# A change to a kernel

A Trainium2 kernel in raw Bass. Each change is traced through the code before it is run; then its result is given, and at the end why.

## The inputs

From the reference program:

~~~python
kernel_name = 'mk_vit_tower_cls_d1_tok_img768_r4_720362'
~~~

The reference program's inputs, by name, type and shape:

~~~text
x: float32 [16, 3, 96, 96]
cls_tok: float32 [1, 1, 192]
L0_tok_W_emb: float32 [768, 192]
L0_tok_b_emb: float32 [192]
L0_tok_pos_embedding: float32 [1, 37, 192]
L0_tok_cls_token: float32 [1, 1, 192]
L0_attn_qkv_w: float32 [576, 192]
L0_attn_out_w: float32 [192, 192]
L0_attn_anchor_q: float32 [1, 12, 192]
L0_attn_w_local: float32 []
L0_attn_w_stride: float32 []
L0_attn_w_global: float32 []
L0_ffn_Wg: float32 [192, 8]
L0_ffn_W1: float32 [8, 192, 768]
L0_ffn_b1: float32 [8, 768]
L0_ffn_W2: float32 [8, 768, 192]
L0_ffn_b2: float32 [8, 192]
~~~

## The kernel

This version passes the check below. Parts that the changes do not touch are left out, as marked.

~~~python
from contextlib import ExitStack
import numpy as np
import concourse.bass as bass
from concourse import mybir
F32 = mybir.dt.float32
F32R = mybir.dt.float32r
I32 = mybir.dt.int32
U32 = mybir.dt.uint32
ALU = mybir.AluOpType
ACT = mybir.ActivationFunctionType
AX = mybir.AxisListType
IMAGES = 16
# ... lines 13 to 19 left out
GROUPS = -(-IMAGES // PER)
# ... lines 21 to 33 left out
TOP = 2
SLOTS = 128
REGION = -(-TOK // SLOTS)
EXTRA = (TOP * TOK - 1) // SLOTS
# ... lines 38 to 45 left out
ROW = WIDE + 2
DIRECT = GROUPS - 3
# ... lines 48 to 121 left out
def build(nc, x, cls_tok, w_emb, b_emb, pos_emb, cls0, qkv_w, out_w, anchor_q, w_loc, w_str, w_glo,
# ... lines 123 to 126 left out
    with ExitStack() as ctx:
# ... lines 128 to 131 left out
        def sem(name):
            return ctx.enter_context(nc.semaphore(name))
        psum = ctx.enter_context(nc.psum_tensor("ps", [128, 8, 512], F32))
        ps = [psum[:, i, :] for i in range(8)]
# ... lines 136 to 145 left out
        row = sb("row", [GTOK, GROUPS, TOP, ROW])
# ... lines 147 to 158 left out
        sel = sb("sel", [GTOK, GROUPS, TOP, E])
        both = sb("both", [GTOK, GROUPS, E])
        run = sb("run", [GTOK, GROUPS + 1, E])
        pick = sb("pick", [GTOK, TOP, E])
        index = sb("index", [GTOK, GROUPS, TOP], U32)
# ... lines 164 to 233 left out
        hid = sb("hid", [SLOTS, DF])
        hidT = sb("hidT", [128, FCH, SLOTS])
        ys = sb("ys", [SLOTS, NY, D])
        token = sb("token", [SLOTS, TOK])
        which = sb("which", [SLOTS, SPREAD])
        hot = sb("hot", [SLOTS, SPREAD, TOK])
        before_last = h
        final = first
        def const(name):
            p, n = CONSTS[name]
            return cst[:p, OFF[name]:OFF[name] + n]
        ident = const("ident")
        blk = const("blk")
        ablk = const("ablk")
        parity = const("parity")
        band = const("band")
        vmask = const("vmask")
        tri = const("tri")
        strided = const("strided")
        before = const("before")
        ident_in = sem("ident_in")
        consts_in = sem("consts_in")
        x_in = [sem(f"x_in{c}") for c in range(CH)]
        wemb_in = sem("wemb_in")
        qkvw_in = sem("qkvw_in")
        outw_in = sem("outw_in")
        pos_in = sem("pos_in")
        anc_in = sem("anc_in")
        wv_in = sem("wv_in")
        wg_in = sem("wg_in")
        w1_in = sem("w1_in")
        b1_in = sem("b1_in")
        bias_out = sem("bias_out")
        bias_in = sem("bias_in")
        dup_in = [sem(f"dup_in{i}") for i in range(len(REPEATS))]
        w2_in = sem("w2_in")
# ... lines 270 to 275 stand in the diff
        added = sem("added")
        xs_in = [sem(f"xs_in{i}") for i in range(NS)]
        out_done = sem("out_done")
        pe_patch_turned = sem("pe_patch_turned")
        pe_base = sem("pe_base")
        pe_weights_turned = sem("pe_weights_turned")
        pe_embedded = sem("pe_embedded")
        pe_xhat_turned = sem("pe_xhat_turned")
        pe_qk = sem("pe_qk")
        pe_v = sem("pe_v")
        pe_key_sums = sem("pe_key_sums")
        pe_keys_turned = sem("pe_keys_turned")
        pe_queries_turned = sem("pe_queries_turned")
        pe_on_anchors = sem("pe_on_anchors")
        pe_keys_values = sem("pe_keys_values")
        pe_scores = sem("pe_scores")
        pe_from_anchors = sem("pe_from_anchors")
        pe_heads = sem("pe_heads")
        pe_projected = sem("pe_projected")
        pe_x2_turned = sem("pe_x2_turned")
        pe_logits = sem("pe_logits")
        pe_places = sem("pe_places")
        pe_counts = sem("pe_counts")
        pe_combine_turned = sem("pe_combine_turned")
        pe_out_bias = sem("pe_out_bias")
        pe_tile_turned = sem("pe_tile_turned")
        pe_hidden = sem("pe_hidden")
        pe_hidden_turned = sem("pe_hidden_turned")
        pe_answers = sem("pe_answers")
        pe_spread = sem("pe_spread")
        dv = sem("dv")
        dv_row_ones = sem("dv_row_ones")
        dv_eps = sem("dv_eps")
        dv_posb_zero = sem("dv_posb_zero")
        dv_class_zero = sem("dv_class_zero")
        dv_one = sem("dv_one")
# ... lines 312 to 397 left out
        def place_bank(g):
            return {DIRECT - 1: ps[2], GROUPS - 1: ps[7]}.get(g, ps[4])
# ... lines 400 to 416 left out
        def _(sp):
# ... lines 418 to 424 left out
            sp.wait_ge(dv_posb_zero, 1)
            sp.dma_start(posa[0:1, :], cls_tok.rearrange("a b d -> (a b) d")).then_inc(pos_in, 16)
            sp.dma_start(posa[1:SEQ, :], pos_emb[0]).then_inc(pos_in, 16)
            sp.dma_start(posb[1:2, :], cls0.rearrange("a b d -> (a b) d")).then_inc(pos_in, 16)
            sp.dma_start(posb[2:SEQ, :], b_emb.partition_broadcast(SEQ - 2)).then_inc(pos_in, 16)
            sp.dma_start(qkvw[:], qkv_w.rearrange("(r p) c -> p r c", p=HALF)).then_inc(qkvw_in, 16)
            sp.dma_start(outw[:], out_w.rearrange("(r p) c -> p r c", p=HALF)).then_inc(outw_in, 16)
            sp.dma_start(wgs[:], wg.rearrange("(i p) e -> p i e", p=HALF)).then_inc(wg_in, 16)
            sp.dma_start(b2s[:], b2).then_inc(wg_in, 16)
            sp.wait_ge(x_in[CH - 1], 16 * GRID)
            sp.wait_ge(wemb_in, 16)
            sp.dma_start(b1s[:], b1).then_inc(b1_in, 16)
            sp.dma_start(w1s[TAIL:END, :, 1, :], b1.partition_broadcast(END - TAIL)).then_inc(b1_in, 16)
            for e in range(0, E, 2):
                sp.dma_start(w1s[:, e:e + 2, 0], w1[e:e + 2, 0:HEAD].rearrange("e p f -> p e f")).then_inc(w1_in, 16)
                sp.dma_start(w1s[0:TAIL, e:e + 2, 1], w1[e:e + 2, HEAD:D].rearrange("e p f -> p e f")).then_inc(w1_in, 16)
            sp.wait_ge(gp_blank, 1)
            sp.dma_start(sent.rearrange("r p c -> p r c"),
                         blank[:].unsqueeze(1).broadcast_to([SLOTS, EMPTY + 1, ROW])).then_inc(sent_blank, 16)
            sp.dma_start(sums[TOK:], blank[:, 0:D]).then_inc(sums_in, 16)
            def load_w2(e):
                sp.dma_start(w2s[:, e], w2[e].rearrange("(k p) c -> p k c", p=128)).then_inc(w2_in if e < AHEAD else w2_late, 16)
            for e in range(AHEAD):
                load_w2(e)
            sp.wait_ge(gp_bias_split, 2)
            sp.wait_ge(b1_in, 32)
            sp.dma_start(halves[0], b1hi[:].bitcast(F32)).then_inc(bias_out, 16)
            sp.dma_start(halves[1], b1lo[:].bitcast(F32)).then_inc(bias_out, 16)
            sp.wait_ge(bias_out, 32)
            sp.dma_start(w1s[TAIL:TAIL + 1, :, 1, :], halves[0:1]).then_inc(bias_in, 16)
            sp.dma_start(w1s[BIAS_LO:END, :, 1, :], halves[1:2]).then_inc(bias_in, 16)
            attention_over(sp)
            sp.dma_start(token[:], consts[:, LOADED:]).then_inc(token_in, 16)
            def repeat_high(e):
                sp.wait_ge(ac_w1_high, e + 1)
                batch = [e in b for b in REPEATS].index(True)
# ... lines 461 to 467 stand in the diff
                else:
                    place_of = sp.value_load(tab[0:1, 1, j - E:j - E + 1], min_val=0, max_val=EMPTY)
                    source = sent[bass.ds(place_of, 1)].rearrange("r p c -> (r p) c")
                sp.dma_start(xs[:, j % NS, :], source).then_inc(xs_in[j % NS], 16)
            for j in range(3):
                load_tile(j)
            for e in REPEATS[1]:
                repeat_high(e)
            for j in range(3, NS):
                load_tile(j)
            for e in range(AHEAD, E):
                load_w2(e)
            for g in range(GROUPS):
                t0, n, _ = group(g)
                sp.wait_ge(dv_first, g + 1)
                sp.dma_start(sums[t0:t0 + n, :], first[0:n, g, :]).then_inc(sums_in, 16)
            for e in REPEATS[2]:
                repeat_high(e)
            sp.wait_ge(dv_tab, 1)
            for j in range(NS, TILES):
                sp.wait_ge(pe_tile_turned, j - NS + 1)
                sp.wait_ge(added, 16 * (j - NS + 1))
                load_tile(j)
            sp.wait_ge(added, 16 * (TILES - SPREAD))
            sp.dma_start(before_last[:, 0:BLOCKS - 1],
                         sums[0:128 * (BLOCKS - 1)].rearrange("(b p) c -> p b c", p=128)).then_inc(last_in, 16)
            sp.dma_start(before_last[0:TOK - 128 * (BLOCKS - 1), BLOCKS - 1], sums[128 * (BLOCKS - 1):TOK]).then_inc(last_in, 16)
            for b in range(0, BLOCKS, 2):
                store_block(sp, b)
            sp.wait_ge(out_done, 16 * BLOCKS)
        @block.tensor
        def _(pe):
            def hold_clock(bank, count):
                for _ in range(count):
                    pe.matmul(bank[:, 0:128], ones[:, 0:128], ones[:, 0:128], start=True, stop=True)
            pe.wait_ge(dv_one, 1)
            hold_clock(ps[4], WARM)
# ... lines 505 to 533 left out
            for k in range(KCH):
                turn_patches(k)
                if k == 1:
                    hold_clock(ps[4], 10)
                if k >= 2:
                    first_parts(k - 2)
                if k == 3:
                    hold_clock(ps[4], 4)
# ... lines 542 to 591 left out
            hold_clock(ps[1], 2)
            xhat_turn(0)
            hold_clock(ps[1], 2)
# ... lines 595 to 668 left out
            def turn_queries(g):
# ... lines 670 to 678 left out
                if g == 0:
                    pe.wait_ge(ac_keys_turned, 2)
                    hold_clock(ps[3], 3)
# ... lines 682 to 741 left out
            def x2_turn(g):
# ... lines 743 to 749 left out
                for i in range(2):
                    last = pe.transpose(x2_bank(g)[0:HALF, i * GTOK:i * GTOK + n],
                                        row[0:n, g, 0, i * HALF:(i + 1) * HALF], ident[0:n, 0:n])
# ... lines 753 to 760 left out
            def places(g):
                t0, n, _ = group(g)
                pe.wait_ge(dv_both, 2 * g + 1)
                if g == GROUPS - 1:
                    pe.wait_ge(ac_heads, GROUPS)
                elif g == DIRECT - 1:
                    pe.wait_ge(ac_strided_queries, GROUPS)
                else:
                    pe.wait_ge(dv_windows, 2 * min(g + 4, GROUPS))
                    if g >= 1:
                        pe.wait_ge(dv_places, g)
                pe.matmul(place_bank(g)[0:n, 0:E], before[0:n, 0:n], both[0:n, g, :], start=True, stop=False)
                pe.matmul(place_bank(g)[0:n, 0:E], ones[0:GTOK, 0:n], run[:, g, :], start=False, stop=True).then_inc(pe_places, 1)
            def turn_combine(gs):
                pe.wait_ge(dv_combine, gs[-1] + 1)
                if gs[0] == 0:
                    pe.wait_ge(dv_windows, 2 * GROUPS)
                else:
                    pe.wait_ge(ac_combine_turned, 1)
                for g in gs:
                    n = group(g)[1]
                    last = pe.transpose(ps[5][0:E, (g - gs[0]) * GTOK:(g - gs[0]) * GTOK + n], comb[0:n, g, :], ident[0:n, 0:n])
                last.then_inc(pe_combine_turned, 1)
            def output_biases(gs):
                pe.wait_ge(ac_combine_turned, 1 if gs[0] == 0 else 2)
                if gs[0] == 0:
                    pe.wait_ge(dv_logits, GROUPS)
                pe.wait_ge(dv_places, GROUPS)
                for g in gs:
                    t0, n, _ = group(g)
                    pe.matmul(ps[(6, 7, 4)[g // 2]][0:n, (g % 2) * 256:(g % 2) * 256 + D], cT[:, t0:t0 + n], b2s[:],
                              start=True, stop=True).then_inc(pe_out_bias, 1)
            for t in range(GROUPS + 5):
                if t == 3:
                    pe.wait_ge(wg_in, 32)
                if GROUPS < t <= GROUPS + 2:
                    hold_clock(ps[3], 2)
# ... lines 798 to 805 stand in the diff
                    key_sums(t - 1)
                    turn_keys(t - 1)
                if 1 <= t < 4:
                    xhat_turn(t + 1)
                if t == GROUPS + 2:
                    pe.wait_ge(ac_keys_turned, GROUPS)
                    hold_clock(ps[3], 4)
                if 0 <= t - 4 < GROUPS:
                    outputs(t - 4, 0)
                if t == GROUPS + 3:
                    places(DIRECT)
                if t == GROUPS + 1:
                    hold_clock(ps[3], 2)
                if t == 3:
                    pe.wait_ge(ac_keys_turned, 3)
                    hold_clock(ps[3], 4)
                if 0 <= t - 3 < GROUPS:
                    scores(t - 3, 0)
                if 0 <= t - 2 < GROUPS:
                    turn_queries(t - 2)
                if t == 3:
                    xhat_turn(5)
                if 0 <= t - 4 < GROUPS:
                    outputs(t - 4, 1)
                if t == GROUPS:
                    pe.wait_ge(ac_keys_turned, GROUPS)
                if GROUPS <= t < GROUPS + 3:
                    hold_clock(ps[3], 2)
                if t == GROUPS + 3:
# ... lines 835 to 847 stand in the diff
                    hold_clock(ps[3], 6)
                if 0 <= t - 3 < GROUPS:
# ... lines 850 to 856 stand in the diff
                if 0 <= t - 4 < GROUPS - 1:
# ... lines 858 to 865 stand in the diff
                    project_qkv(t)
                if t == 0:
                    turn_anchors()
                    xhat_turn(1)
                    embed(2)
                    embed(3)
            hold_clock(ps[3], 3)
            places(GROUPS - 1)
            pe.wait_ge(dv_both, 2 * GROUPS)
            pe.matmul(ps[0][0:1, 0:E], ones[0:GTOK, 0:1], run[:, GROUPS, :], start=True, stop=True).then_inc(pe_counts, 1)
            hold_clock(ps[3], 3)
            turn_combine(range(4))
            hold_clock(ps[3], 3)
            output_biases(range(4))
# ... lines 880 to 887 stand in the diff
                    pe.wait_ge(dv_x_low, j - 1)
                pe.transpose(ps[j % 2][:, 0:SLOTS], xs[:, j % NS, 0:HEAD], ident)
                pe.transpose(ps[j % 2][:, SLOTS:2 * SLOTS],
                             xs[:, j % NS, HEAD:WIDE],
                             ident).then_inc(pe_tile_turned, 1)
            def of_expert(weights, expert):
                return weights[:, bass.ds(expert, 1)].rearrange("p e f -> p (e f)")
            def hidden(j, expert):
                pe.wait_ge(ac_x_high, j + 1)
                pe.wait_ge(dv_x_low, j + 1)
                for c in range(2):
                    if j >= 1:
                        pe.wait_ge(dv_hidden if c else ac_hidden, j)
                    cols = slice(c * PASS, (c + 1) * PASS)
                    products = ((xhi[:, j % 2, 0, :], w1hi[:, :, 0, cols]),
                                (xlo[:, j % 2, :], w1hi[:, :, 0, cols]),
                                (xhi[:, j % 2, 0, :], w1lo[:, :, 0, cols]),
                                (xhi[:, j % 2, 1, :], w1hi[:, :, 1, cols]),
                                (xend[:, j % 2, :], w1lo[0:END, :, 1, cols]))
                    for n, (xx, ww) in enumerate(products):
                        last = pe.matmul(ps[2 + c][:, 0:PASS], xx, of_expert(ww, expert),
                                         start=(n == 0), stop=(n == len(products) - 1))
                    last.then_inc(pe_hidden, 1)
            def turn_hidden(j):
                if j >= 1:
                    pe.wait_ge(ac_hidden_turned, j)
                    pe.wait_ge(dv_hidden_turned, j)
                for c in range(2):
                    pe.wait_ge(dv_hidden if c else ac_hidden, j + 1)
                    for k in range(3):
                        last = pe.transpose(ps[4 + c][:, k * 128:(k + 1) * 128],
                                            hid[:, (3 * c + k) * 128:(3 * c + k + 1) * 128], ident)
                    last.then_inc(pe_hidden_turned, 1)
            def answers(j, expert):
                if j >= 2:
                    pe.wait_ge(ac_answers, j - 1)
                pe.wait_ge(ac_hidden_turned, j + 1)
                pe.wait_ge(dv_hidden_turned, j + 1)
                for k in range(FCH):
                    last = pe.matmul(ps[6 + j % 2][:, 0:D], hidT[:, k, :],
                                     of_expert(w2s[:, :, k, :], expert),
                                     start=(k == 0), stop=(k == FCH - 1))
                last.then_inc(pe_answers, 1)
            def spread(j):
                s = j - (TILES - SPREAD)
                pe.wait_ge(ac_answers, j + 1)
                pe.wait_ge(dv_hot, s + 1)
                for b, bank in enumerate(SPREAD_BANKS):
                    n = min(128, TOK - 128 * b)
                    ins = pe.matmul(ps[bank][0:n, 0:D], hot[:, s, 128 * b:128 * b + n], ys[:, j % NY, :],
                                    start=(s == 0), stop=(s == SPREAD - 1))
                    if s == SPREAD - 1:
                        ins.then_inc(pe_spread, 1)
# ... lines 941 to 946 stand in the diff
            for j in range(TILES + 1):
                if j < E:
                    pe.wait_ge(ac_w1_high, j + 1)
                    pe.wait_ge(dv_w1_low, j + 1)
                    for batch, repeated in enumerate(REPEATS):
                        if j == repeated[0]:
                            pe.wait_ge(dup_in[batch], 16 * len(repeated))
                    experts[j] = pe.value_load(own[0:1, j:j + 1], min_val=0, max_val=E - 1)
                elif j < TILES:
                    if j == E:
                        pe.wait_ge(dv_tab, 1)
                    experts[j] = pe.value_load(tab[0:1, 0, j - E:j - E + 1], min_val=0, max_val=E - 1)
                if j < TILES:
                    hidden(j, experts[j])
                if j == 1:
                    pe.wait_ge(w2_in, 16 * AHEAD)
                if j == AHEAD + 1:
                    pe.wait_ge(w2_late, 16 * (E - AHEAD))
                if j >= 1:
                    answers(j - 1, experts[j - 1])
                if j + 2 < TILES:
                    turn_tokens(j + 2)
                if j == 0:
                    pe.wait_ge(dv_first, GROUPS)
                if j < TILES:
                    turn_hidden(j)
                if j == TILES - 1:
                    spread(TILES - SPREAD)
            spread(TILES - 1)
        @block.vector
        def _(ve):
            links = [0]
            def link(ins):
                links[0] += 1
                ins.then_inc(dv, 1)
                ve.wait_ge(dv, links[0])
# ... lines 983 to 1099 left out
            def route(g, found):
# ... lines 1101 to 1104 left out
                if g >= DIRECT:
# ... lines 1106 to 1109 left out
                link(ve.tensor_tensor(sel[0:n, g], topi[0:n, g, 0:TOP].unsqueeze(2).broadcast_to([n, TOP, E]),
                                      const("order")[0:n, :].unsqueeze(1).broadcast_to([n, TOP, E]), ALU.is_equal))
# ... lines 1112 to 1115 left out
            def route_kept(g):
                route(g, logit[0:group(g)[1], g, :])
# ... lines 1118 to 1120 left out
            def shares(g):
# ... lines 1122 to 1124 left out
                link(ve.reciprocal(row[0:n, g, 0, WIDE:WIDE + 1], share[0:n, g, 1:2]))
                ve.wait_ge(gp_row, g + 1)
                link(ve.tensor_tensor(row[0:n, g, 1, WIDE:WIDE + 1], row[0:n, g, 0, WIDE:WIDE + 1], share[0:n, g, 0:1], ALU.mult))
            def send(g, placed):
                n = group(g)[1]
                choose = ve.tensor_tensor(pick[0:n], sel[0:n, g], placed.unsqueeze(1).broadcast_to([n, TOP, E]), ALU.mult)
                if g >= DIRECT - 1:
                    choose.then_inc(dv_places, 1)
                    ve.wait_ge(dv_places, g + 1)
                else:
                    link(choose)
                with nc.allow_low_precision(reason="row numbers: whole, one term of each sum is not zero"):
                    ve.tensor_reduce(index[0:n, g, :], pick[0:n], AX.X, ALU.add).then_inc(dv_row, 1)
            def send_kept(g):
                send(g, slot[0:group(g)[1], g, :])
            def send_direct(g):
                ve.wait_ge(pe_places, g + 1)
                send(g, place_bank(g)[0:group(g)[1], 0:E])
            def combine(g):
                n = group(g)[1]
                link(ve.tensor_scalar(part[0:n], sel[0:n, g, 0, :], row[0:n, g, 0, WIDE:WIDE + 1], None, ALU.mult))
                ve.scalar_tensor_tensor(comb[0:n, g, :], sel[0:n, g, 1, :], row[0:n, g, 1, WIDE:WIDE + 1], part[0:n],
                                        ALU.mult, ALU.add).then_inc(dv_combine, 1)
                ve.wait_ge(dv_combine, g + 1)
            ve.wait_ge(gp_route_zero, 3)
            ve.wait_ge(consts_in, 16)
            ve.wait_ge(gp_ktok_one, 1)
            patches_over(ve)
            for t in range(GROUPS + 5):
                if t == 1:
                    ve.wait_ge(ac_anchor_sum, 1)
                if t == 2:
                    blend_masks()
                if t == 3:
                    turning_over(ve)
                    embedding_over(ve)
                if 0 <= t - 3 < GROUPS:
                    own_blocks(t - 3)
                    over_anchors(t - 3)
                if 0 <= t - 1 < GROUPS:
# ... lines 1165 to 1171 stand in the diff
                    send_direct(DIRECT - 1)
                if 0 <= t - 3 < GROUPS:
                    windows(t - 3, 1)
                if t == GROUPS + 1:
                    shares(0)
                    send_kept(0)
                    combine(0)
                if t == GROUPS + 2:
                    route_direct(DIRECT)
                if t == GROUPS + 3:
# ... lines 1182 to 1189 stand in the diff
                if 0 <= t - 5 < DIRECT:
                    take_logits(t - 5)
                if 0 <= t - 6 < DIRECT - 1:
                    take_places(t - 6)
                if t == GROUPS + 1:
# ... lines 1195 to 1201 stand in the diff
                    embedded(t + 3)
                if t == 0:
                    blend()
                    embedded(2)
                if t == 0:
                    embedded(3)
            shares(GROUPS - 2)
            send_direct(GROUPS - 2)
# ... lines 1210 to 1217 stand in the diff
            for r in (TAIL, BIAS_LO):
                link(ve.tensor_copy(xend[r:r + 1], ones[r:r + 1, 0:2].unsqueeze(2).broadcast_to([1, 2, SLOTS])))
            def weights_low(e):
                ve.wait_ge(ac_w1_high, e + 1)
                ve.tensor_tensor(w1lo[:, e, 0], w1s[:, e, 0], w1hi[:, e, 0].bitcast(F32), ALU.subtract)
                ve.tensor_tensor(w1lo[0:TAIL, e, 1], w1s[0:TAIL, e, 1], w1hi[0:TAIL, e, 1].bitcast(F32),
                                 ALU.subtract).then_inc(dv_w1_low, 1)
            ve.wait_ge(pe_counts, 1)
            ve.tensor_copy(counts[:], ps[0][0:1, 0:E]).then_inc(dv_count, 1)
            ve.wait_ge(dv_count, 1)
            weights_low(0)
            weights_low(1)
            count, start, end, rest = (tiles[:, k, :] for k in range(4))
            link(ve.tensor_tensor(full[:], counts[:].unsqueeze(2).broadcast_to([1, E, REGION - 1]),
                                  const("full").rearrange("p (e r) -> p e r", e=E), ALU.is_gt))
            link(ve.tensor_reduce(count, full[:], AX.X, ALU.add))
            link(ve.tensor_tensor(ge[:, 0, 0:E, :], count.unsqueeze(1).broadcast_to([1, E, E]),
                                  tri[0:1].rearrange("p (a b) -> p a b", a=E), ALU.mult))
            link(ve.tensor_reduce(start, ge[:, 0, 0:E, :], AX.X, ALU.add))
            link(ve.tensor_tensor(end, start, count, ALU.add))
            link(ve.tensor_scalar(rest, count, -1.0, float(REGION), ALU.mult, ALU.add))
            number = const("tile").rearrange("p (j e) -> p j e", e=E)
            link(ve.tensor_tensor(ge[:, 0], number, end.unsqueeze(1).broadcast_to([1, EXTRA, E]), ALU.is_ge))
            link(ve.tensor_tensor(ge[:, 1], ge[:, 0], rest.unsqueeze(1).broadcast_to([1, EXTRA, E]), ALU.mult))
            link(ve.tensor_reduce(tabf[:], ge[:], AX.X, ALU.add))
            link(ve.tensor_tensor(tabf[:, 1, :], tabf[:, 1, :], number[:, :, 0], ALU.add))
            link(ve.tensor_scalar(tabf[:, 0, :], tabf[:, 0, :], float(E - 1), None, ALU.min))
            link(ve.tensor_scalar(tabf[:, 1, :], tabf[:, 1, :], 1.0, float(EMPTY), ALU.add, ALU.min))
            ve.tensor_copy(tab[:], tabf[:]).then_inc(dv_tab, 1)
            def tokens_low(j):
                ve.wait_ge(ac_x_high, j + 1)
                if j >= 2:
                    ve.wait_ge(pe_hidden, 2 * (j - 1))
                ve.tensor_tensor(xlo[:, j % 2, :], ps[j % 2][:, 0:SLOTS], xhi[:, j % 2, 0].bitcast(F32), ALU.subtract)
                ve.tensor_tensor(xhi[TAIL:128, j % 2, 1, :], ps[j % 2][TAIL:128, SLOTS:2 * SLOTS],
                                 xhi[TAIL:128, j % 2, 1].bitcast(F32), ALU.subtract).then_inc(dv_x_low, 1)
# ... lines 1254 to 1288 left out
        def _(ac):
# ... lines 1290 to 1309 left out
            def root(g, layer):
# ... lines 1311 to 1321 left out
                dst, done = (xn[0:n, g, :], ac_xhat) if layer == 0 else (row[0:n, g, 0, 0:D], ac_x2)
# ... lines 1323 to 1348 left out
            def heads_out(g):
                t0, n, _ = group(g)
                ac.wait_ge(pe_heads, g + 1)
                if g >= 2:
                    ac.wait_ge(pe_projected, g - 1)
                ac.activation(oT[:, g % 2, :, 0:n],
                              ps[7][0:HALF, 0:2 * GTOK].rearrange("p (i t) -> p i t", i=2)[:, :, 0:n], ACT.Copy).then_inc(ac_heads, 1)
# ... lines 1356 to 1368 left out
                if g >= 2:
                    ac.wait_ge(pe_on_anchors, g - 1)
                ac.activation(qgT[:, g % 2, :, 0:n],
                              ps[1][0:HALF, 0:2 * GTOK].rearrange("p (i t) -> p i t", i=2)[:, :, 0:n], ACT.Copy).then_inc(ac_global_queries, 1)
            def weight(g):
                t0, n, _ = group(g)
                ac.wait_ge(dv_top, g + 1)
                ac.activation(share[0:n, g, 0:1], top[0:n, g, 0:1], ACT.Exp, bias=top[0:n, g, 1:2],
                              scale=-1.0).then_inc(ac_weight_exp, 1)
            def x2_out(g):
                t0, n, _ = group(g)
                ac.wait_ge(pe_x2_turned, g + 1)
                if g >= 2:
                    ac.wait_ge(pe_logits, g - 1)
                ac.activation(x2T[:, g % 2, :, 0:n],
                              x2_bank(g)[0:HALF, 0:2 * GTOK].rearrange("p (i t) -> p i t", i=2)[:, :, 0:n],
                              ACT.Copy).then_inc(ac_x2_turned, 1)
            patches_over(ac)
            def combine_out(c):
                lo, hi = 4 * c * GTOK, (4 * GTOK, TOK)[c]
                ac.wait_ge(pe_combine_turned, c + 1)
                ac.activation(cT[:, lo:hi], ps[5][0:E, 0:hi - lo], ACT.Copy).then_inc(ac_combine_turned, 1)
            def weights_high(e):
                ac.activation(w1hi[:, e, 0], w1s[:, e, 0], ACT.Copy)
                ac.activation(w1hi[0:TAIL, e, 1], w1s[0:TAIL, e, 1], ACT.Copy).then_inc(ac_w1_high, 1)
            for t in range(GROUPS + 5):
                if 0 <= t - 1 < GROUPS:
                    t0, n, imgs = group(t - 1)
                    ac.wait_ge(pe_keys_turned, t)
                    if t - 1 >= 3:
                        ac.wait_ge(pe_scores, 2 * (t - 3))
                    ac.activation(kT[:, (t - 1) % 3, :, 0:n + imgs],
                                  ps[3][0:HALF, 0:2 * (GTOK + PER)].rearrange("p (i t) -> p i t", i=2)[:, :, 0:n + imgs], ACT.Copy).then_inc(ac_keys_turned, 1)
                if 1 <= t < 4:
                    xhat_out(t + 1)
                if 0 <= t - 2 < GROUPS:
# ... lines 1405 to 1414 stand in the diff
                    root(GROUPS - 1, 1)
                    weight(GROUPS - 2)
                    x2_out(GROUPS - 1)
                    weight(GROUPS - 1)
                    attention_over(ac)
                    ac.wait_ge(w1_in, 16 * E)
                    weights_high(0)
                if 0 <= t - 5 < GROUPS - 2:
                    x2_out(t - 5)
                if 0 <= t - 3 < GROUPS:
                    g = t - 3
                    t0, n, imgs = group(g)
                    ac.wait_ge(pe_from_anchors, g + 1)
                    if g >= 2:
                        ac.wait_ge(pe_heads, g - 1)
                    ac.activation(qx[:, g % 2, 1, :, 0:n], halves_of(ps[0][0:HALF, 0:2 * GTOK], n), ACT.Copy).then_inc(ac_from_anchors, 1)
                if 0 <= t - 6 < DIRECT - 1:
                    weight(t - 6)
                if t == GROUPS + 2:
                    weight(DIRECT)
                if t < GROUPS:
                    t0, n, _ = group(t)
                    ac.wait_ge(pe_qk, t + 1)
                    if t >= 1:
                        ac.wait_ge(dv_features, t)
                    ac.activation(qkexp[0:n, :], ps[2][0:n, 0:2 * D], ACT.Exp, bias=epsv[0:n, 1:2]).then_inc(ac_exp, 1)
                    ac.wait_ge(pe_v, t + 1)
                    if t >= 3:
                        ac.wait_ge(gp_head_values, 2 * (t - 2))
                    ac.activation(vtok[0:n, t % 3, :], ps[3][0:n, 0:D], ACT.Copy).then_inc(ac_v, 1)
                if t == 0:
                    anchors_out()
                    xhat_out(1)
                    root(2, 0)
                    turning_over(ac)
                if t + 3 < GROUPS:
                    root(t + 3, 0)
                if 0 <= t - 4 < GROUPS - 2:
                    root(t - 4, 1)
# ... lines 1454 to 1461 stand in the diff
                if j >= 2:
                    ac.wait_ge(pe_hidden, 2 * (j - 1))
                ac.activation(xhi[:, j % 2], ps[j % 2][:, 0:2 * SLOTS].rearrange("p (i t) -> p i t", i=2), ACT.Copy)
                ac.activation(xend[0:TAIL, j % 2, :], ps[j % 2][0:TAIL, SLOTS:2 * SLOTS], ACT.Copy).then_inc(ac_x_high, 1)
            def weigh(j):
                ac.wait_ge(pe_answers, j + 1)
                if j >= NY:
                    ac.wait_ge(added, 16 * (j - NY + 1))
                ac.activation(ys[:, j % NY, :], ps[6 + j % 2][:, 0:D], ACT.Copy,
                              scale=xs[:, j % NS, WIDE:WIDE + 1]).then_inc(ac_answers, 1)
            weights_high(5)
            tokens_high(0)
            tokens_high(1)
            for j in range(TILES):
                ac.wait_ge(pe_hidden, 2 * j + 1)
                if j >= 1:
                    ac.wait_ge(pe_hidden_turned, 2 * j - 1)
                ac.activation(hid[:, 0:PASS], ps[2][:, 0:PASS], ACT.Relu).then_inc(ac_hidden, 1)
                if j >= 1:
                    weigh(j - 1)
                if j + 2 < TILES:
                    tokens_high(j + 2)
                if j + 6 < E:
                    weights_high(j + 6)
                ac.wait_ge(pe_hidden_turned, 2 * j + 1)
                if j >= 1:
                    ac.wait_ge(pe_answers, j)
                ac.activation(hidT[:, 0:3, :].rearrange("p k t -> p (k t)"), ps[4][:, 0:PASS], ACT.Copy).then_inc(ac_hidden_turned, 1)
            weigh(TILES - 1)
            for b in range(1, BLOCKS, 2):
                store_block(ac, b)
        @block.gpsimd
        def _(po):
            linked = {}
            for k, w in enumerate((w_loc, w_str, w_glo)):
                po.dma_start(wv[:, k:k + 1], w.partition_broadcast(GTOK)).then_inc(wv_in, 16)
            for i in range(2):
                po.dma_start(anc[0][:, i, :], anchor_q.rearrange("o a (b d) -> (o a b) d", d=HD)[i * HA:(i + 1) * HA, :]).then_inc(anc_in, 16)
            def link(ins, signal=gp):
                linked[id(signal)] = linked.get(id(signal), 0) + 1
                ins.then_inc(signal, 1)
                po.wait_ge(signal, linked[id(signal)])
            po.wait_ge(dv_anchors, 2)
            po.wait_ge(consts_in, 16)
            for i in range(2):
                link(po.tensor_tensor(aqT[:, i], anc[3][:, i, :].unsqueeze(1).broadcast_to([HA, HH, HD]),
                                      ablk.rearrange("p (a d) -> p a d", d=HD), ALU.mult), gp_anchors)
            link(po.memset(qktok[96:GTOK + 1], 1.0), gp_ktok_one)
            link(po.memset(blank[:, 0:WIDE + 1], 0.0))
            link(po.tensor_copy(blank[:, WIDE + 1:ROW].bitcast(U32), const("number")[:, GROUPS:GROUPS + 1]), gp_blank)
            link(po.tensor_copy(own[:], const("expert")), gp_own)
            for g in range(GROUPS):
                link(po.tensor_copy(row[:, g, :, WIDE + 1].bitcast(U32),
                                    const("number")[0:GTOK, g:g + 1].broadcast_to([GTOK, TOP])))
            link(po.memset(both[:], 0.0), gp_route_zero)
            link(po.memset(run[:, 0, :], 0.0), gp_route_zero)
            link(po.tensor_copy(run[0:1, 0, :], const("region")), gp_route_zero)
            po.wait_ge(b1_in, 32)
            link(po.tensor_copy(b1hi[:], b1s[:]), gp_bias_split)
            link(po.tensor_tensor(b1lo[:], b1s[:], b1hi[:].bitcast(F32), ALU.subtract), gp_bias_split)
            def copy_row(g):
                n = group(g)[1]
                po.wait_ge(ac_x2, g + 1)
                link(po.tensor_copy(row[0:n, g, :, D:WIDE], row[0:n, g, 0, HEAD:D].unsqueeze(1).broadcast_to([n, TOP, TAIL])))
                link(po.tensor_copy(row[0:n, g, 1, 0:D], row[0:n, g, 0, 0:D]), gp_row)
            def scatter(g):
                n = group(g)[1]
                po.wait_ge(dv_row, g + 1)
# ... lines 1530 to 1536 stand in the diff
                if g >= 4:
                    copy_row(g - 4)
                po.wait_ge(ac_v, g + 1)
                if g >= 2:
                    po.wait_ge(pe_keys_values, g - 1)
                for i in range(2):
                    v = vtok[0:n, g % 3, i * HALF:(i + 1) * HALF].rearrange("p (r c) -> p r c", c=TW)
                    link(po.tensor_tensor(vm[0:n, g % 2, i], v.unsqueeze(2).broadcast_to([n, PAIRS, 2 * PER, TW]),
                                          vmask[0:n, :].unsqueeze(1).unsqueeze(3).broadcast_to([n, PAIRS, 2 * PER, TW]),
                                          ALU.mult), gp_masked_values)
                if g == 0:
                    turning_over(po)
                    embedding_over(po)
                    link(po.memset(vexp[:], 0.0), gp_vexp_zero)
                if g >= 2:
                    po.wait_ge(pe_heads, g - 1)
                for a in range(2):
                    link(po.tensor_copy(
                        vexp[0:n, g % 2].rearrange("p (r a) c -> p r a c", a=2)[:, :, a, a * HD:(a + 1) * HD],
                        vtok[0:n, g % 3].rearrange("p (r c) -> p r c", c=TW)[:, :, a * HD:(a + 1) * HD]), gp_head_values)
            po.wait_ge(sent_blank, 16)
            copy_row(2)
            scatter(0)
            copy_row(3)
            scatter(1)
            scatter(2)
            copy_row(4)
            scatter(3)
            copy_row(5)
            scatter(4)
            scatter(5)
            po.wait_ge(sums_in, 16 * (GROUPS + 1))
            for j in range(TILES - SPREAD):
                po.wait_ge(ac_answers, j + 1)
                if j >= 1:
# ... lines 1572 to 1593 left out
~~~

## The check

Each version is built for the chip and then run in the instruction-level simulator with its race detector on. The run must end, and the outputs must be finite and agree with the reference within bounds. A version can fail by a data race, a semaphore race, a deadlock, NaN or inf, wrong values, a read of memory that it has not written, or a refusal by the build. The simulator fills memory that was never written with NaN and refuses most reads of bytes that still belong to an earlier tile.

## Change 1, to the kernel above

~~~diff
--- before.py
+++ after.py
@@ -270,6 +270,7 @@
         w2_late = sem("w2_late")
         sent_blank = sem("sent_blank")
         sent_in = sem("sent_in")
+        sent_late = [sem(f"sent_late{i}") for i in range(4)]
         sums_in = sem("sums_in")
         token_in = sem("token_in")
         last_in = sem("last_in")
@@ -461,7 +462,9 @@
                 sp.dma_start(w1hi[TAIL:128, e, 1, :].bitcast(F32), w1hi[0:TAIL, e, 1, :].bitcast(F32)).then_inc(dup_in[batch], 16)
             for e in REPEATS[0]:
                 repeat_high(e)
-            sp.wait_ge(sent_in, 16 * TOP * GROUPS)
+            sp.wait_ge(sent_in, 16 * TOP * (GROUPS - 2))
+            for i in range(4):
+                sp.wait_ge(sent_late[i], 16)
             def load_tile(j):
                 if j < E:
                     source = sent[j * REGION]
@@ -798,8 +801,6 @@
                 if 0 <= t - 3 < GROUPS:
                     through_anchors(t - 3)
                     keys_values(t - 3)
-                if t == GROUPS + 2:
-                    places(DIRECT - 1)
                 if t == 2:
                     hold_clock(ps[5], 4)
                 if 0 <= t - 1 < GROUPS:
@@ -835,13 +836,17 @@
                     hold_clock(ps[3], 2)
                     pe.wait_ge(dv_h2, GROUPS - 1)
                     project_out(GROUPS - 1)
-                    hold_clock(ps[3], 4)
+                    hold_clock(ps[3], 3)
                     x2_turn(GROUPS - 2)
-                    hold_clock(ps[3], 2)
+                    hold_clock(ps[3], 1)
                 if 0 <= t - 3 < GROUPS:
                     from_anchors(t - 3)
                 if t - 5 == GROUPS - 1 or 0 <= t - 5 < GROUPS - 2:
                     x2_turn(t - 5)
+                if t == GROUPS + 4:
+                    places(GROUPS - 2)
+                if t == GROUPS + 2:
+                    places(DIRECT - 1)
                 if t == GROUPS + 2:
                     hold_clock(ps[3], 4)
                 if t == 3:
@@ -850,7 +855,7 @@
                     scores(t - 3, 1)
                 if 0 <= t - 5 < GROUPS:
                     logits(t - 5)
-                if GROUPS <= t < GROUPS + 3:
+                if GROUPS <= t < GROUPS + 2:
                     hold_clock(ps[3], 2)
                 if 0 <= t - 6 < DIRECT - 1:
                     places(t - 6)
@@ -858,8 +863,6 @@
                     project_out(t - 4)
                 if t == GROUPS + 3:
                     hold_clock(ps[3], 3)
-                if t == GROUPS + 4:
-                    places(GROUPS - 2)
                 if 1 <= t < GROUPS - 3:
                     embed(t + 3)
                 if t < GROUPS:
@@ -880,8 +883,11 @@
             turn_combine(range(4, GROUPS))
             hold_clock(ps[3], 4)
             output_biases(range(4, GROUPS))
-            pe.wait_ge(sent_in, 16 * TOP * GROUPS)
-            hold_clock(ps[3], 6)
+            for i in range(3):
+                pe.wait_ge(sent_late[i], 16)
+                hold_clock(ps[3], 3)
+            pe.wait_ge(sent_late[3], 16)
+            hold_clock(ps[3], 7)
             def turn_tokens(j):
                 pe.wait_ge(xs_in[j % NS], 16 * (j // NS + 1))
                 if j >= 2:
@@ -941,6 +947,7 @@
             pe.wait_ge(dv_count, 1)
             turn_tokens(0)
             turn_tokens(1)
+            hold_clock(ps[3], 5)
             pe.wait_ge(gp_own, 1)
             pe.wait_ge(bias_in, 32)
             experts = {}
@@ -1165,7 +1172,7 @@
                     scaled_queries(t - 1)
                 if 0 <= t - 3 < GROUPS:
                     windows(t - 3, 0)
-                if 0 <= t - 6 < DIRECT - 1:
+                if 0 <= t - 6 < DIRECT:
                     route_kept(t - 6)
                 if t == GROUPS + 2:
                     shares(DIRECT - 1)
@@ -1182,8 +1189,6 @@
                     shares(DIRECT)
                     send_direct(DIRECT)
                     residual(GROUPS - 1)
-                    combine(DIRECT - 1)
-                    combine(DIRECT)
                     route_direct(GROUPS - 2)
                 if 0 <= t - 4 < GROUPS - 1:
                     residual(t - 4)
@@ -1195,7 +1200,6 @@
                     shares(1)
                     send_kept(1)
                     combine(1)
-                    route_kept(DIRECT - 1)
                 if t < GROUPS:
                     features(t)
                 if 1 <= t < GROUPS - 3:
@@ -1210,8 +1214,8 @@
             route_direct(GROUPS - 1)
             shares(GROUPS - 1)
             send_direct(GROUPS - 1)
-            combine(GROUPS - 2)
-            combine(GROUPS - 1)
+            for g in range(DIRECT - 1, GROUPS):
+                combine(g)
             attention_over(ve)
             link(ve.tensor_scalar(xend[TAIL:BIAS_LO], ones[TAIL:BIAS_LO, 0:2].unsqueeze(2).broadcast_to([BIAS_LO - TAIL, 2, SLOTS]),
                                   0.0, None, ALU.mult))
@@ -1405,10 +1409,10 @@
                     spread(t - 2)
                 if t == 3:
                     xhat_out(5)
+                if 0 <= t - 4 < GROUPS:
+                    heads_out(t - 4)
                 if t == GROUPS + 2:
                     weight(DIRECT - 1)
-                if 0 <= t - 4 < GROUPS:
-                    heads_out(t - 4)
                 if t == GROUPS + 3:
                     root(GROUPS - 2, 1)
                     x2_out(GROUPS - 2)
@@ -1454,8 +1458,8 @@
                 if t >= GROUPS + 3:
                     weights_high(t - GROUPS - 2)
             combine_out(0)
+            weights_high(3)
             combine_out(1)
-            weights_high(3)
             weights_high(4)
             def tokens_high(j):
                 ac.wait_ge(pe_tile_turned, j + 1)
@@ -1530,7 +1534,8 @@
                 for k in range(TOP):
                     po.indirect_dma_start(sent.rearrange("r p c -> (r p) c"),
                                           bass.IndirectOffsetOnAxis(ap=index[0:n, g, k:k + 1], axis=0),
-                                          row[0:n, g, k, :], None).then_inc(sent_in, 16)
+                                          row[0:n, g, k, :],
+                                          None).then_inc(sent_in if g < GROUPS - 2 else sent_late[TOP * (g - GROUPS + 2) + k], 16)
             patches_over(po)
             for g in range(GROUPS):
                 t0, n, imgs = group(g)
~~~

### Trace

1. Hunks in order.
- Four semaphores `sent_late[0..3]` are added.
- SP waits on `sent_in` for `16 * TOP * (GROUPS - 2)` and on each `sent_late`.
- PE moves `places(DIRECT - 1)` (ps[2]) and `places(GROUPS - 2)` (ps[4]) to just behind `x2_turn`, and resizes holds on ps[3].
- The PE wait on `sent_in` becomes four waits with holds; a hold of 5 follows `turn_tokens(1)`.
- DVE runs `route_kept(2)` one trip later, at t=8, and all of `combine(2..5)` after `send_direct(5)`.
- AC puts `heads_out` before `weight(DIRECT - 1)`, and `weights_high(3)` before `combine_out(1)`.
- GpSimd selects the scatter semaphore by group and k.

2. Sizes. The scatters run 0 to 5 and `copy_row` ends at 5, so GROUPS=6 and DIRECT=3. The loop trips are t=0..10.

3. Scatter counts. For g=0..3 there are 4*2 DMAs of 16 each, so `sent_in` reaches 128; the new wait is 16*2*4=128. For g=4 the index is 2*(4-6+2)+k = 0,1; for g=5 it is 2,3. Each late semaphore gets exactly one DMA and one wait value of 16. The Trainium skill's DMA page says the full 16 means all data landed. SP waits for all twelve before `load_tile(0)` reads `sent`. PE reads `xs` behind `xs_in`, so dropping its own `sent_in` wait exposes no read. Every printed 192-wait is replaced. The late semaphores add four names to the visible ones.

4. Could `places(2)` in its new place form a cycle? It waits `dv_both` >= 5 and `ac_strided_queries` >= 6. The DVE increment comes from `route_kept(2)`, at t=8 behind `windows(5, 0)`. That needs PE's `scores(5, 0)`, issued at t=8 before the new place. `take_logits(2)` ran at DVE t=7, so `logit` is already kept. DVE then runs `shares(2)`, which needs AC's `weight(2)`, and `send_direct(2)`, which waits `pe_places` >= 3.

5. AC at t=8 now runs `heads_out(4)` first, waiting `pe_heads` >= 5 and `pe_projected` >= 3. Its producer `outputs(4, 1)` stands on PE before `places(2)`, and `windows(4, 1)` was on DVE at t=7. Then `weight(2)` waits `dv_top` >= 3, raised by `route_kept(2)`. DVE reaches that without `weight(2)`. The chain is outputs, heads_out, weight, shares, send_direct, with no return edge in the printed lines.

6. The `x2_turn(3)` now in front of `places(2)` needs x2 of group 3: `root(3, 1)` on AC at t=7, after `residual(3)` on DVE at t=7. Both are before the t=8 waits. `windows(5, 1)` is behind `send_direct(2)` on DVE and needs `scores(5, 1)`, which PE issues after `places(2)`. PE does not need `windows(5, 1)` before `places(2)`. AC's `x2_out(3)` is fed, then PE's `logits(3)`, DVE's `route_direct(3)`, and AC's `weight(3)`. This order closes.

7. GpSimd around it: `shares(2)` waits `gp_row` >= 3 from `copy_row(2)`, which stands before `scatter(0)`. `copy_row(3)` then precedes `scatter(1)`. `copy_row(4)` is behind `scatter(2)`, whose `dv_row` >= 3 comes from `send_direct(2)`. None of these waits for work behind itself.

8. `places(4)` at t=10 waits `dv_both` >= 9, `dv_windows` >= 12 and `dv_places` >= 4. `route_direct(4)` is at DVE t=9 behind `send_direct(3)` and `residual(5)`. Their sources on PE are `places(3)` at t=9, `project_out(5)` at t=9 and `logits(4)` at t=9. All precede t=10. `logits(5)` behind it waits for AC's `x2_out(5)`, which stands behind `weight(4)`; that needs only `route_direct(4)`. No cycle. The `pe_places` order remains 0,1,2,3,4,5.

9. PSUM for `places(4)`: does ps[4] still hold something at t=10? Place values of group 3 are protected by `dv_places` >= 4, and windows by `dv_windows` >= 12. The open question is whether `x2_bank(5)` is ps[4], since AC may now be reading that bank; formerly `logits(5)` stood between. `x2_bank` is in left-out lines. The printed waits name windows and places as ps[4]'s other users, so nothing printed shows a clash.

10. PSUM for `places(2)`: its ps[2] is covered by the strided-queries wait; `hidden(0)` comes long after `send_direct(2)`. Whether `x2_bank(3)` shares ps[2] is likewise left out. The steps between it and its old place show no printed ps[2] write.

11. `combine(2..5)`: g runs 2,3,4,5, so `dv_combine` becomes 3,4,5,6 and each own wait g+1 matches. Inputs `sel` and `row` are indexed by g and remain intact; `part` is reused in queue order with `link` and the `dv_combine` wait between. PE's `turn_combine(range(4))` waits for 4 after `places(5)` and counts. `send_direct(5)` needs only `places(5)`, which stands before it, so DVE reaches combine. `attention_over(ve)` still comes after every combine.

12. `route` order on DVE is 1 (t=7), 2 and then 3 (t=8), so the `run` prefix chain and `dv_both` counts stay ordered. `send_kept(1)` at t=7 does not use group 2.

13. `weights_high`: 0 and 1 at t=9, 2 at t=10, then 3, 4, 5. The `ac_w1_high` counts still match e+1. `weights_high(3)` has no wait and touches no combine data. `combine_out(1)` still brings `ac_combine_turned` to 2.

14. Holds on ps[3]: the last printed ps[3] readers are AC's key and value copies, with `ac_keys_turned` >= 6 awaited at t=6 and t=8. The added hold after `turn_tokens(1)` is before `hidden(0)`, whose c=1 pass starts with `start=True` on the same engine. The Trainium skill's TensorE page gives matmuls start and completion in program order, so no stale hold value remains in the sum. `hold_clock` reads only `ones`.

15. Weighing: counts, data and queue order close in all printed lines. The riskiest new access is the ps[4] write of `places(4)` ahead of `logits(5)`, closed against windows and places by `dv_windows` at 12 and `dv_places` at 4; the unseen `x2_bank` leaves a remainder. The forecast is a pass.

Verdict before the run: it passes the check (chance of passing: 82 in 100).

### Result

The version passed the check. It also gave the right result on a Trainium2 chip.

## Why change 1 passed

A near version failed with a semaphore race:

~~~text
SemaphoreRace: PE (I-1364) waits for semaphore $122 sent_in >= 144, which can be met by Pool (I-4803) (incremented it to 16), Pool (I-4806) (incremented it to 32), Pool (I-4815) (incremented it to 48), Pool (I-4818) (incremented it to 64), Pool (I-4822) (incremented it to 80), Pool (I-4825) (incremented it to 96), Pool (I-4834) (incremented it to 112), Pool (I-4837) (incremented it to 128), Pool (I-4846) (incremented it to 144) and also by Pool (I-4818) (incremented it to 64), Pool (I-4822) (incremented it to 80), Pool (I-4825) (incremented it to 96), Pool (I-4834) (incremented it to 112), Pool (I-4837) (incremented it to 128), Pool (I-4846) (incremented it to 144), Pool (I-4849) (incremente [cut]
~~~

From that version to this one:

~~~diff
--- before.py
+++ after.py
@@ -271,4 +271,5 @@
         sent_blank = sem("sent_blank")
         sent_in = sem("sent_in")
+        sent_late = [sem(f"sent_late{i}") for i in range(4)]
         sums_in = sem("sums_in")
         token_in = sem("token_in")
@@ -462,5 +463,7 @@
             for e in REPEATS[0]:
                 repeat_high(e)
-            sp.wait_ge(sent_in, 16 * TOP * GROUPS)
+            sp.wait_ge(sent_in, 16 * TOP * (GROUPS - 2))
+            for i in range(4):
+                sp.wait_ge(sent_late[i], 16)
             def load_tile(j):
                 if j < E:
@@ -881,8 +884,8 @@
             hold_clock(ps[3], 4)
             output_biases(range(4, GROUPS))
-            for scattered in range(TOP * (GROUPS - 2) + 1, TOP * GROUPS):
-                pe.wait_ge(sent_in, 16 * scattered)
+            for i in range(3):
+                pe.wait_ge(sent_late[i], 16)
                 hold_clock(ps[3], 3)
-            pe.wait_ge(sent_in, 16 * TOP * GROUPS)
+            pe.wait_ge(sent_late[3], 16)
             hold_clock(ps[3], 7)
             def turn_tokens(j):
@@ -1532,5 +1535,6 @@
                     po.indirect_dma_start(sent.rearrange("r p c -> (r p) c"),
                                           bass.IndirectOffsetOnAxis(ap=index[0:n, g, k:k + 1], axis=0),
-                                          row[0:n, g, k, :], None).then_inc(sent_in, 16)
+                                          row[0:n, g, k, :],
+                                          None).then_inc(sent_in if g < GROUPS - 2 else sent_late[TOP * (g - GROUPS + 2) + k], 16)
             patches_over(po)
             for g in range(GROUPS):
~~~

The easiest place to break was the pacing of PE's holds by scatter completions. With GROUPS = 6 there are 12 scatters of 16 each. The near version put all of them on `sent_in` and made PE wait for `16 * scattered`, beginning at 9 × 16 = 144 out of a total of 192.

Its message says that 144 can be met by the nine Pool increments from I-4803 to I-4846, and also by a set that starts at I-4818 and goes on at least to I-4849, where the message is cut. That is a partial count on a shared semaphore. For these DMA increments the checker's rule is that one which the wait did not count must be ordered after the wait or after the increments that it counted. The Trainium skill's page on DMA gives the ground: transfers finish independently, and transfers in flight that share a semaphore can fill each other's count.

The line that keeps it right is `.then_inc(sent_in if g < GROUPS - 2 else sent_late[TOP * (g - GROUPS + 2) + k], 16)`. Groups 4 and 5 map to indices 0, 1, 2 and 3, so each late semaphore has one DMA, awaited at 16. The other 8 DMAs give `sent_in` exactly 128, and SP waits for `16 * TOP * (GROUPS - 2)` = 128, the full total. SP also waits for all four late semaphores before `load_tile(0)` reads `sent`.

The trace in hindsight. The forecast was right. Step 3 decided it: 8 × 16 = 128 is the whole of `sent_in`, and each late semaphore has one DMA and the value 16. It did not spell out that a partial count can race, but its reasons exclude that.
Step 9 is false where it says the waits "name windows and places as ps[4]'s other users". `output_biases` also writes ps[4] for groups 4 and 5, `turn_hidden` writes it for c = 0, and the warm-up hold writes it too. In queue order the warm-up comes before `places(4)` and the other two after it.
Steps 9 and 10 left `x2_bank` open because its line is left out. The pass settles that for the simulator, and the right result on the chip is a separate run. Step 4's link from `windows(5, 0)` to `scores(5, 0)` also rests on left-out code.

To carry over. When waits are added to pace work by the completions of several DMAs in flight, check that each wait asks for whole increments of its DMAs, and that it asks for the full total of its semaphore, that the semaphore belongs to one DMA, or that each increment it does not count is ordered after the wait or after the increments that it counts. Then recount every waiter after the increments are split.
